# A change to a kernel

A Trainium2 kernel in raw Bass for eight cores. Each change is traced through the code before it is run; then its result is given, and at the end why.

## The inputs

From the reference program:

~~~python
kernel_name = 'mk_conv_preact_d2_conv_nchw256_b1e158'
_drawn_inputs = setup_inputs
def setup_inputs(seed: int = 0):
    np.random.seed(seed)
    _w = jnp.asarray
    def _rec_inputs():
        import jax
        import jax.numpy as jnp
        _gk = jax.random.key(seed)
        x = -0.000125 + 0.9999 * jax.random.normal(jax.random.fold_in(_gk, 1), (8, 256, 128, 128), jnp.float32)
        return x
    x = _rec_inputs()
    def _L0_conv_setup():
        import jax, jax.numpy as jnp
        import numpy as np
        HEADS = 4
        DIM_HEAD = 32
        EPS = 1e-05
        key = jax.random.key(seed)
        ks = jax.random.split(key, 4)
        B, dim, H, W = (8, 256, 128, 128)
        hidden = HEADS * DIM_HEAD
        x = jax.random.normal(ks[0], (B, dim, H, W), dtype=jnp.float32)
        qkv_w = jax.random.normal(ks[1], (3 * hidden, dim), dtype=jnp.float32) * (1.0 / np.sqrt(dim))
        conv_w = jax.random.normal(ks[2], (dim, hidden), dtype=jnp.float32) * (1.0 / np.sqrt(hidden))
        conv_b = jax.random.normal(ks[3], (dim,), dtype=jnp.float32) * 0.01
        gamma = jnp.ones((dim,), dtype=jnp.float32)
        beta = jnp.zeros((dim,), dtype=jnp.float32)
        return {'x': x, 'qkv_w': qkv_w, 'conv_w': conv_w, 'conv_b': conv_b, 'gamma': gamma, 'beta': beta}
    _L0_conv_all = _L0_conv_setup()
    _L0_conv_in = {k: v for k, v in _L0_conv_all.items() if k in ('qkv_w', 'conv_w', 'conv_b', 'gamma', 'beta', )}
    del _L0_conv_all
    def _L1_conv_setup():
        import jax, jax.numpy as jnp
        import numpy as np
        key = jax.random.key(seed)
        k1, k2, k3, k4 = jax.random.split(key, 4)
        B, C, O, H, W = (32, 256, 256, 56, 56)
        HID = max(C // 16, 8)
        x = jax.random.normal(k1, (B, C, H, W), dtype=jnp.float32)
        w_conv = jax.random.normal(k2, (O, C, 1, 1), dtype=jnp.float32) / np.sqrt(C)
        w_se1 = jax.random.normal(k3, (HID, C), dtype=jnp.float32) / np.sqrt(C)
        w_se_out = jax.random.normal(k4, (O * C, HID), dtype=jnp.float32) / np.sqrt(HID)
        return {'x': x, 'w_conv': w_conv, 'w_se1': w_se1, 'w_se_out': w_se_out}
    _L1_conv_all = _L1_conv_setup()
    _L1_conv_in = {k: v for k, v in _L1_conv_all.items() if k in ('w_conv', 'w_se1', 'w_se_out', )}
    del _L1_conv_all
    return {
        "x": x,
        "L0_conv_qkv_w": _L0_conv_in["qkv_w"],
        "L0_conv_conv_w": _L0_conv_in["conv_w"],
        "L0_conv_conv_b": _L0_conv_in["conv_b"],
        "L0_conv_gamma": _L0_conv_in["gamma"],
        "L0_conv_beta": _L0_conv_in["beta"],
        "L1_conv_w_conv": _L1_conv_in["w_conv"],
        "L1_conv_w_se1": _L1_conv_in["w_se1"],
        "L1_conv_w_se_out": _L1_conv_in["w_se_out"],
    }
def setup_inputs(seed=0):
    import zlib
    import numpy as np
    out = dict(_drawn_inputs(seed))
    spreads = {'L0_conv_gamma': (1.0, 0.6), 'L0_conv_beta': (0.0, 0.1)}
    factors = {'L0_conv_qkv_w': 8.0, 'L0_conv_conv_w': 8.0, 'L0_conv_conv_b': 8.0}
    for name, (base, spread) in spreads.items():
        noise = np.random.default_rng([zlib.crc32(name.encode()), seed]).standard_normal(out[name].shape)
        drawn = base * np.exp(spread * noise) if base else spread * noise
        out[name] = jnp.asarray(drawn.astype(out[name].dtype))
    for name, factor in factors.items():
        out[name] = (out[name] * factor).astype(out[name].dtype)
    return out
~~~

## The kernel

This version passes the check below. Parts that the changes do not touch are left out, as marked.

~~~python
import concourse.bass as bass
from concourse import mybir
from contextlib import ExitStack
F32 = mybir.dt.float32
F32R = mybir.dt.float32r
BF16 = mybir.dt.bfloat16
ALU = mybir.AluOpType
ACT = mybir.ActivationFunctionType
AXX = mybir.AxisListType.X
P = 128
HEADS, DH = 4, 32
HID = HEADS * DH
GC = 8
T = 512
NT = T // P
EPS = 1e-5
BIG = 3.0e38
PARTS = ((0, 0), (0, 1), (1, 0))
def block_program(nc, x, x_tok, qkv_t, conv_t, vecs_in, w1_t, se1_t, se_w, out):
    NCH = x.shape[0]
    NH = x.shape[2]
    N = NCH * T
    C = NH * P
    J = se1_t.shape[2]
    S1C = C + 2
    JS = P // J
    PAIRS = NCH // 2
    pieces = [(c, 2) for c in range(0, NCH - 8, 2)] + [(c, 1) for c in range(NCH - 8, NCH - 1)]
    q_dram = nc.dram_tensor("q_dram", (NCH, P, T), F32, kind="Internal").ap()
    se_dram = nc.dram_tensor("se_dram", (P, J // 2, C), F32, kind="Internal").ap()
    ctx = ExitStack()
    with ctx:
        def sb(name, shape, dtype=F32):
            return ctx.enter_context(nc.sbuf_tensor(name, shape, dtype))
        def sem(name):
            return ctx.enter_context(nc.semaphore(name))
# ... lines 37 to 46 left out
        WB = wT[:, :, 0:C]
# ... lines 48 to 61 left out
        WS = e_hl[:, :, :, :].rearrange("p t s c -> p (t s c)").rearrange("p (s h o) -> p s h o", s=2, h=NH)
        xhl = sb("xhl", [P, 2, 2, NH, T], F32R)
        qhl = sb("qhl", [P, 2, 2 * T], F32R)
        qhl_tok = qhl[:, :, :].rearrange("p u (t s c) -> p u t s c", t=NT, s=2)
        xt = sb("xt", [P, 2, NT * C])
        xt_v = xt[:, :, :].rearrange("p u (t c) -> p u t c", t=NT)
        xt_hl = sb("xt_hl", [P, NT, S1C + C], F32R)
# ... lines 69 to 77 left out
        MT = sb("MT", [P, C])
# ... lines 79 to 84 left out
        MOST = NCH - 10
        SIDE = [MOST + 2 * n for n in range(3)]
        side_mean, side_sq, side_dev, side_dd, side_d = (ctxm[:, n * len(SIDE):(n + 1) * len(SIDE)] for n in range(5))
        side_shift = ctxm[:, 32:34]
        MORE = MOST / (NCH - MOST)
# ... lines 90 to 92 left out
        DEVS, D2S, VS = (sm[:, n:n + 2, :] for n in (0, 4, 6))
        pz = bn[:, :, :, :].rearrange("p h c s -> p (h c s)")[:, 0:C]
        spread = pz[:, :].rearrange("p (h c) -> p h c", h=NH)
        bn_rest = bn[:, :, :, :].rearrange("p h c s -> p (h c s)")[:, C:]
        qs = bn_rest[:, 0:NCH]
        qinv = bn_rest[:, NCH:NCH + 2 * NT * HEADS].rearrange("p (u a) -> p u a", u=2)
        DV, NADSQ, ADSQ, DEVSQ, MEANX = NM, SVAR, D2, DEV, VAR1
        hid = convT[:, 0:4]
        sq_cols = [convT[:, 4 + NH * n:4 + NH * (n + 1)] for n in range(PAIRS)]
        se1R = gram[:, :].rearrange("p (h m) -> p h m", h=NH)
        weights = sT[:, 1, :]
        xt_flat = xt_hl[:, :, :].rearrange("p t c -> p (t c)")
        pair_slots = [xhl[:, 0, :, :, :],
                      xt_flat[:, 0:4 * T].rearrange("p (c s n) -> p c s n", c=2, s=2),
                      qhl[:, :, :].rearrange("p c (s n) -> p c s n", s=2)]
        q_pairs = [pair_slots[n % 3] for n in range(PAIRS)]
        raw_slots = [work[:, 2 * w * T:2 * (w + 1) * T].rearrange("p (c n) -> p c n", c=2) for w in (3, 0, 1)]
        raw_slots = [xt[:, 0, :].rearrange("p (c n) -> p c n", c=2), raw_slots[0],
                     xt[:, 1, :].rearrange("p (c n) -> p c n", c=2)] + raw_slots[1:]
        raw_slot = [n % 5 for n in range(PAIRS)]
        raw_use = [raw_slot[:n + 1].count(raw_slot[n]) for n in range(PAIRS)]
        q_raw = [raw_slots[raw_slot[n]] for n in range(PAIRS)]
        scratch = work[:, 4 * T:6 * T].bitcast(BF16).rearrange("p (c n) -> p c n", c=4)
        scratch_last = [wide[:, h * T:(h + 1) * T].bitcast(BF16).rearrange("p (c n) -> p c n", c=2) for h in range(NH)]
        se_0 = work[:, :].rearrange("p (j o) -> p j o", j=J)
        se_1 = [xhl[:, 1, :, :, :].rearrange("p s h n -> p (s h n)").bitcast(F32).rearrange("p (j o) -> p j o", j=J // 2),
                xt[:, :, :].rearrange("p u c -> p (u c)").rearrange("p (j o) -> p j o", j=J // 2)]
        def se_sb(h, j):
            return se_0[:, j, :] if h == 0 else se_1[j // (J // 2)][:, j % (J // 2), :]
        x1_first = xt_flat[:, 0:4 * T].rearrange("p (s h n) -> p s h n", s=2, h=NH)
        PS = ctx.enter_context(nc.psum_tensor("PS", [P, 8, T], F32))
        ps_k = [PS[:, 0, :], PS[:, 7, :]]
        ps_qc, ps_qt, ps_eT, ps_qT = PS[:, 1, :], PS[:, 2, :], PS[:, 3, :], PS[:, 4, :]
        ps_S, ps_gram = PS[:, 5, 0:S1C], PS[:, 6, 0:2 * HID]
        mix_ring = [PS[:, 2 * n:2 * n + 2, :] for n in range(4)]
        ring = [PS[:, n, :] for n in (4, 5, 6, 7)]
        ps_sT, ps_ctx = [PS[:, 3, 0:P], PS[:, 2, 0:P]], PS[:, 3, C:C + P]
        ps_mt, ps_gm = PS[:, 5, 0:C], PS[:, 3, 0:C]
        ps_wb = [PS[:, 2, 0:C], PS[:, 3, 0:C]]
        ps_gmean1, ps_dev1, ps_hid, ps_const = PS[:, 0, 0:NH], PS[:, 0, 8:8 + NH], PS[:, 0, 16:17], PS[:, 0, 24:24 + NH]
        ps_gvar1 = PS[:, 1, 0:NH]
        ps_gmean, ps_gvar = (PS[:, 4, n:n + NH] for n in (0, 8))
        ps_ymean, ps_yvar = PS[:, 4, 64:64 + NH], PS[:, 6, 2 * HID:2 * HID + NH]
        ps_ctxm = PS[:, 7, 0:P]
        ps_qbias, ps_vbias = PS[:, 4, 0:1], PS[:, 0, P:2 * P]
        x_in = [sem(f"x_in{n}") for n in range(len(pieces))]
        x_last = [sem(f"x_last{h}") for h in range(NH)]
        wqk_in, wc_in, w1_in, se1_in, vec_in = (sem(n) for n in ("wqk_in", "wc_in", "w1_in", "se1_in", "vec_in"))
        se_bounced, se_in = sem("se_bounced"), [sem(f"se_in{h}") for h in range(NH)]
        pool_step, consts = sem("pool_step"), sem("consts")
# ... lines 143 to 159 left out
        gram_ready, mu_ready, gm_ps, ymean_ps, pz_ready, yvar_ps, yvar_ready, a_ready = (
            sem(n) for n in ("gram_ready", "mu_ready", "gm_ps", "ymean_ps", "pz_ready", "yvar_ps", "yvar_ready", "a_ready"))
        q_in = [sem(f"q_in{n}") for n in range(5)]
        mixh_act, mixh_pool, mixl_ready = (sem(n) for n in ("mixh_act", "mixh_pool", "mixl_ready"))
        ring_full, ring_used, sq_done = sem("ring_full"), sem("ring_used"), sem("sq_done")
        mean1_ready, gmean1_ps, var1_ready, gvar1_ps, gvar1_ready, dev1_ready, vec1_ready = (
            sem(n) for n in ("mean1_ready", "gmean1_ps", "var1_ready", "gvar1_ps", "gvar1_ready", "dev1_ready", "vec1_ready"))
        se1r_ready, hidden_ps, hidden_exp, weights_ready = (sem(n) for n in ("se1r_ready", "hidden_ps", "hidden_exp", "weights_ready"))
        wb_ps, wb_ready, wsh_ready, ws_ready, const_ps = (
            sem(n) for n in ("wb_ps", "wb_ready", "wsh_ready", "ws_ready", "const_ps"))
        x1f_ready, x1h_ready, x1l_pool, x1l_dve, x1_used = (sem(n) for n in ("x1f_ready", "x1h_ready", "x1l_pool", "x1l_dve", "x1_used"))
        stored = sem("stored")
        SE_PIECES = 4
        SE_IN = [16 * 4, 16 * 3]
        MIXED = NH * PAIRS
        LOWS = PAIRS + 1
        WIDE = 5
        SQUARES = PAIRS - WIDE
        block = ctx.enter_context(nc.Block())
        def mix_high_ready(engine, n):
            engine.wait_ge(q_in[raw_slot[n]], 16 * raw_use[n])
            if n >= 3:
                engine.wait_ge(ring_full, NH * (n - 2))
            elif n == 0:
                engine.wait_ge(qc_ps, NCH - 1)
            elif n == 1:
                engine.wait_ge(S_ps, NCH)
            else:
                engine.wait_ge(gram_ps, NCH)
        @block.sync
        def _(sp):
            for n, (c, size) in enumerate(pieces):
                sp.dma_start(x_sb[:, c:c + size, :, :].rearrange("p c h n -> p c (h n)"),
                             x[c:c + size].rearrange("c p h n -> p c (h n)")).then_inc(x_in[n], 16)
                if n == 1:
                    sp.dma_start(wT[:, :, :], qkv_t).then_inc(wqk_in, 16)
            for h in range(NH):
                sp.dma_start(x_sb[:, NCH - 1, h, :], x[NCH - 1, :, h, :]).then_inc(x_last[h], 16)
            def load_tokens(g):
                u = g % 2
                if g >= 2:
                    sp.wait_ge(xtl_ready, g - 1)
                sp.dma_start(xt_v[:, u, :, :], x_tok[g]).then_inc(xt_in[u], 16)
            def spill(g):
                sp.wait_ge(qT_sb, g + 1)
                sp.dma_start(q_dram[g], qT[:, g % 2, :]).then_inc(q_st[g % 2], 16)
            def load_queries(n):
                if n >= 5:
                    sp.wait_ge(mixl_ready, n - 4 + LOWS - PAIRS)
                sp.dma_start(q_raw[n], q_dram[2 * n:2 * n + 2].rearrange("c p n -> p c n"))\
                  .then_inc(q_in[raw_slot[n]], 16)
            def load_se(h, k):
                js = slice(k * (J // SE_PIECES), (k + 1) * (J // SE_PIECES))
                dst = se_0 if h == 0 else xt[:, :, :].rearrange("p u c -> p (u c)").rearrange("p (j o) -> p j o", j=J // 2)
                off = 0 if h == 0 else J // 2
                sp.dma_start(dst[:, js.start - off:js.stop - off, :], se_w[h][:, js, :]).then_inc(se_in[h], 16)
            for h in range(NH):
                sp.wait_ge(x_last[h], 16)
            for g in range(2):
                load_tokens(g)
            sp.dma_start(convT[:, :], conv_t).then_inc(wc_in, 16)
            sp.dma_start(vecs[:, :, :], vecs_in).then_inc(vec_in, 16)
            sp.dma_start(w1T[:, :, :], w1_t).then_inc(w1_in, 16)
            sp.dma_start(se1T[:, :, :], se1_t).then_inc(se1_in, 16)
# ... lines 224 to 238 left out
            sp.wait_ge(eT_ps, NCH)
            load_queries(3)
            sp.wait_ge(ql_ready, NCH)
            sp.wait_ge(qT_ps, NCH)
            load_queries(4)
            spill(NCH - 1)
            for u in range(2):
                sp.wait_ge(q_st[u], 16 * (NCH // 2))
            sp.wait_ge(se_bounced, 16)
            sp.wait_ge(qc_ps, NCH)
            for n in range(5, PAIRS):
                load_queries(n)
                if n == 8:
                    sp.dma_start(se_1[0], se_dram).then_inc(se_in[1], 16)
            for low_of, h, k in ((11, 0, 3), (12, 1, 3), (13, 0, 0), (14, 0, 1), (15, 1, 2)):
                sp.wait_ge(mixl_ready, low_of + 1 + LOWS - PAIRS)
                load_se(h, k)
            sp.wait_ge(sq_done, NH * WIDE)
            load_se(0, 2)
            for n in range(NCH):
                if n < NCH - 1:
                    sp.wait_ge(ring_used, MIXED + NH * (n + 1))
                    sp.dma_start(out[n], x_sb[:, n, :, :]).then_inc(stored, 16)
                else:
                    for h in range(NH):
                        sp.wait_ge(ring_used, MIXED + NH * n + h + 1)
                        sp.dma_start(out[n, :, h, :], x_sb[:, n, h, :]).then_inc(stored, 16)
            sp.wait_ge(stored, 16 * (NCH - 1 + NH))
        @block.gpsimd
        def _(pool):
            gp = nc.gpsimd
            steps = [0]
            def step(ins):
                steps[0] += 1
                ins.then_inc(pool_step, 1)
                pool.wait_ge(pool_step, steps[0])
# ... lines 275 to 287 left out
            for g in range(2):
                pool.wait_ge(xh_ready, g + 1)
                gp.tensor_tensor(xhl[:, g, 1, :, :], x_sb[:, g, :, :], xhl[:, g, 0, :, :].bitcast(F32),
                                 ALU.subtract).then_inc(xl_ready, 1)
            halves = bn[:, 1, SIDE[0]:SIDE[0] + 2 * len(SIDE), :].rearrange("p (n c) (s k) -> p n (c s) k", c=2, k=3)
            step(gp.memset(halves[:, :, :, 0], T / 2.0))
            pool.wait_ge(shift_seen, 1)
            step(gp.tensor_scalar(side_shift[:, 0:1], bn[:, 1, 0, 1:2], 0.5, None, ALU.mult))
            pool.sem_inc(shift_ready, 1)
            pool.wait_ge(side_sums, len(SIDE))
            step(gp.tensor_tensor(side_dev, side_mean, bn[:, 1, 0, 1:2].to_broadcast([P, len(SIDE)]), ALU.subtract))
            step(gp.tensor_tensor(side_dd, side_dev, side_dev, ALU.mult))
            step(gp.tensor_scalar(side_d, side_dd, T / 2.0, None, ALU.mult))
            step(gp.tensor_tensor(halves[:, :, :, 2], side_sq[:, :, None].to_broadcast([P, len(SIDE), 4]),
                                  side_d[:, :, None].to_broadcast([P, len(SIDE), 4]), ALU.subtract))
            step(gp.tensor_copy(halves[:, :, :, 1], side_mean[:, :, None].to_broadcast([P, len(SIDE), 4])))
            pool.sem_inc(side_ready, 1)
            pool.wait_ge(xgvar_ready, 1)
            gp.tensor_tensor(RR, S1, powers[:, :], ALU.pow).then_inc(xdev_ready, 1)
            def low_tokens(g):
                pool.wait_ge(xth_ready, g + 1)
                gp.tensor_tensor(xt_hl[:, :, S1C:S1C + C], xt_v[:, g % 2, :, :], xt_hl[:, :, 0:C].bitcast(F32),
                                 ALU.subtract).then_inc(xtl_ready, 1)
            low_tokens(0)
            for g in range(NCH):
                u = g % 2
                pool.wait_ge(q_inv, g + 1)
                q4 = q_sb[:, u, :, :].rearrange("p (t e) d -> p t e d", e=HEADS)
                gp.tensor_tensor(q4, q4, qinv[:, u, :].rearrange("p (t e) -> p t e", e=HEADS)[:, :, :, None]
                                 .to_broadcast([P, NT, HEADS, DH]), ALU.mult).then_inc(qn_ready, 1)
                if g + 1 < NCH:
                    low_tokens(g + 1)
                pool.wait_ge(qh_ready, g + 1)
                gp.tensor_tensor(qhl_tok[:, u, :, 1, :], q_tok[:, u, :, :], qhl_tok[:, u, :, 0, :].bitcast(F32),
                                 ALU.subtract).then_inc(ql_ready, 1)
            def mix_high(n):
                mix_high_ready(pool, n)
                gp.tensor_copy(q_pairs[n][:, :, 0, :], q_raw[n]).then_inc(mixh_pool, 1)
            def mix_low(n):
                if n < 3:
                    pool.wait_ge(mixh_act, n + 1)
                elif n % 2 == 0:
                    pool.wait_ge(mixh_act, n // 2 + 2)
                else:
                    pool.wait_ge(mixh_pool, n // 2)
                for c in ((0, 1), (1, 2)) if n == 1 else ((0, 2),):
                    gp.tensor_tensor(q_pairs[n][:, c[0]:c[1], 1, :], q_raw[n][:, c[0]:c[1], :],
                                     q_pairs[n][:, c[0]:c[1], 0, :].bitcast(F32), ALU.subtract).then_inc(mixl_ready, 1)
                    if n == 1 and c[0] == 0:
                        pool.wait_ge(vec_in, 16)
                        pool.wait_ge(yvar_ready, 1)
                        step(gp.tensor_tensor(RS, VB, powers[:, :], ALU.pow))
                        gp.tensor_tensor(A, RS, vecs[:, 1, :], ALU.mult).then_inc(a_ready, 1)
            for n in range(3):
                mix_low(n)
            for n in range(3, PAIRS):
                if n % 2 == 1:
                    mix_high(n)
                mix_low(n)
            gp.tensor_tensor(AD, A, DELTA, ALU.mult)
            step(gp.tensor_tensor(TT, vecs[:, 0, :], DELTA, ALU.add))
            gp.tensor_tensor(MEANX, meanx[:, :], AD, ALU.add)
            gp.tensor_tensor(ADSQ, AD, AD, ALU.mult)
            step(gp.tensor_tensor(TT, vecs[:, 0, :], TT, ALU.subtract))
            gp.tensor_scalar(NADSQ, ADSQ, -1.0, None, ALU.mult)
            step(gp.tensor_tensor(CC, TT, A, ALU.mult))
            step(gp.tensor_tensor(CC, CC, vecs[:, 2, :], ALU.add))
            gp.tensor_tensor(MEAN1, CC, MEANX, ALU.add).then_inc(mean1_ready, 1)
            pool.wait_ge(se1_in, 16)
            gp.tensor_copy(se1R[:, :, :].rearrange("p h (j i) -> p (h j) i", i=JS),
                           se1T[:, :, :].rearrange("p h j -> p (h j)")[:, :, None].to_broadcast([P, NH * J, JS])).then_inc(se1r_ready, 1)
            pool.wait_ge(ring_full, NH * (PAIRS - 2))
            step(gp.tensor_copy(x1_first[:, 0, :, :], x_sb[:, 0, :, :]))
            gp.tensor_tensor(x1_first[:, 1, :, :], x_sb[:, 0, :, :], x1_first[:, 0, :, :].bitcast(F32),
                             ALU.subtract).then_inc(x1f_ready, 1)
            pool.wait_ge(gvar1_ready, 1)
# ... lines 364 to 366 left out
            def low(n, h):
                pool.wait_ge(x1h_ready, NH * (n - 1) + h + 1)
                b = (n + 1) % 2
                gp.tensor_tensor(xhl[:, b, 1, h, :], x_sb[:, n, h, :], xhl[:, b, 0, h, :].bitcast(F32),
                                 ALU.subtract).then_inc(x1l_pool, 1)
# ... lines 372 to 376 left out
        def _(act):
            sc = nc.scalar
            act.wait_ge(wqk_in, 16)
            act.wait_ge(consts, 1)
            sc.activation(sinv[:, :], ones[:, 0:1], ACT.Exp)
            sc.activation(xt_hl[:, :, C:S1C], ones[:, 0:NT * (S1C - C)].rearrange("p (t c) -> p t c", t=NT), ACT.Copy)
            def high(g):
                if g >= 2:
                    act.wait_ge(qc_ps, g - 1)
                sc.activation(xhl[:, g % 2, 0, :, :], x_sb[:, g, :, :], ACT.Copy).then_inc(xh_ready, 1)
            act.wait_ge(x_in[0], 16)
            for g in range(2):
                high(g)
            act.wait_ge(shift_ready, 1)
            for n, c in enumerate(SIDE):
                for k in range(2):
                    if c + k < NCH - 8:
                        act.wait_ge(x_in[(c + k) // 2], 16)
                    else:
                        act.wait_ge(x_in[(NCH - 8) // 2 + c + k - (NCH - 8)], 16)
                sc.activation(side_out[:, 2 * n, :, :], x_sb[:, c:c + 2, 1, :], ACT.Copy, scale=1.0 / (2 * T),
                              accum_out=side_mean[:, n:n + 1])
                sc.activation(side_out[:, 2 * n + 1, :, :], x_sb[:, c:c + 2, 1, :], ACT.Square, scale=-0.5,
                              bias=side_shift[:, 0:1], accum_out=side_sq[:, n:n + 1]).then_inc(side_sums, 1)
            act.wait_ge(xdev_ready, 1)
            for w in (1, 0):
                cols = slice(w * HID, (w + 1) * HID)
                for h in range(NH):
                    sc.activation(wqk[:, 0, h, cols], wT[:, h, cols], ACT.Copy, scale=RR[:, h:h + 1]).then_inc(wh_ready, 1)
            def exp_k(g):
                u = g % 2
                act.wait_ge(negmax_ready, g + 1)
                if g >= 2:
                    act.wait_ge(eT_ps, g - 1)
                sc.activation(e_k[:, u, :], ps_k[u], ACT.Exp, bias=shifts[:, (g + 1) % 3, 0:1]).then_inc(ek_ready, 1)
            def rescale(g):
                u = g % 2
                if g >= 2:
                    act.wait_ge(acc_done, g - 1)
                sc.activation(alpha[:, u:u + 1], shifts[:, g % 3, 0:1], ACT.Exp, scale=-1.0,
                              bias=shifts[:, (g + 1) % 3, 0:1]).then_inc(alpha_ready, 1)
            def copy_eT(g):
                act.wait_ge(eT_ps, g + 1)
                if g >= 1:
                    act.wait_ge(S_ps, g)
                sc.activation(e_hl[:, :, 0, :], ps_eT.rearrange("p (t c) -> p t c", t=NT), ACT.Copy).then_inc(eh_ready, 1)
            def high_tokens(g):
                act.wait_ge(xt_in[g % 2], 16 * (g // 2 + 1))
                if g >= 1:
                    act.wait_ge(S_ps, g)
                sc.activation(xt_hl[:, :, 0:C], xt_v[:, g % 2, :, :], ACT.Copy).then_inc(xth_ready, 1)
            def copy_qc(g):
                act.wait_ge(qc_ps, g + 1)
                if g >= 2:
                    act.wait_ge(qt_ps, g - 1)
                sc.activation(qc[:, g % 2, :], ps_qc, ACT.Identity, bias=qbias[:, 0:1]).then_inc(qc_sb, 1)
            def exp_q(g):
                act.wait_ge(q_shift, g + 1)
                sc.activation(q_sb[:, g % 2, :, :], q_sb[:, g % 2, :, :], ACT.Exp).then_inc(q_exp, 1)
            def high_q(g):
                act.wait_ge(qn_ready, g + 1)
                if g >= 2:
                    act.wait_ge(gram_ps, g - 1)
                sc.activation(qhl_tok[:, g % 2, :, 0, :], q_tok[:, g % 2, :, :], ACT.Copy).then_inc(qh_ready, 1)
            def copy_qT(g):
                act.wait_ge(qT_ps, g + 1)
                if g >= 2:
                    act.wait_ge(q_st[g % 2], 16 * (g // 2))
                sc.activation(qT[:, g % 2, :], ps_qT, ACT.Copy, accum_out=qs[:, g:g + 1]).then_inc(qT_sb, 1)
            high_tokens(0)
            act.wait_ge(qbias_ps, 1)
            sc.activation(qbias[:, :], ps_qbias, ACT.Copy).then_inc(qbias_ready, 1)
            for g in range(NCH + 1):
                if g >= 1:
# ... lines 451 to 456 left out
                    exp_k(g)
                    if g == 0:
                        act.wait_ge(qbias_ready, 1)
                    copy_qc(g)
                    rescale(g)
                if g == 1:
                    exp_q(0)
                if 1 <= g < NCH:
                    high_tokens(g)
                if g + 2 < NCH:
                    high(g + 2)
            act.wait_ge(vbias_ps, 1)
            sc.activation(vbias[:, :], ps_vbias, ACT.Copy).then_inc(vbias_ready, 1)
            def mix_high(n):
                mix_high_ready(act, n)
                sc.activation(q_pairs[n][:, :, 0, :], q_raw[n], ACT.Copy).then_inc(mixh_act, 1)
            mix_high(0)
            high_q(NCH - 1)
            act.wait_ge(sT_ps, 1)
            sc.activation(sT[:, 0, :], ps_sT[0], ACT.Copy, scale=RR[:, 0:1]).then_inc(sT_act, 1)
            copy_qT(NCH - 1)
            mix_high(1)
            act.wait_ge(mt_ps, 1)
            sc.activation(MT[:, :], ps_mt, ACT.Copy).then_inc(mt_ready, 1)
            sc.activation(MThl[:, 0, :], ps_mt, ACT.Copy).then_inc(mth_ready, 1)
            def squares(n, h):
                pairs = (2 * n, 2) if n < WIDE else (WIDE + n, 1)
                act.wait_ge(ring_used, NH * (sum(pairs) - 1) + h + 1)
                earlier = NH * n + h - (n > WIDE)
                if earlier >= 1:
                    act.wait_ge(sq_done, earlier)
                sc.activation(scratch if pairs[1] == 2 else scratch_last[h], x_sb[:, 2 * pairs[0]:2 * sum(pairs), h, :], ACT.Square,
                              scale=float(N) ** -0.5, bias=NB[:, h:h + 1], accum_out=sq_cols[n][:, h:h + 1]).then_inc(sq_done, 1)
            mix_high(2)
            mix_high(4)
            for u in range(2):
                act.wait_ge(q_st[u], 16 * (NCH // 2))
            for n in range(SQUARES):
                squares(n, 0)
                if 2 * n + 6 < PAIRS:
                    mix_high(2 * n + 6)
                squares(n, 1)
            def high_mixed(n):
                for h in range(NH):
                    if n == 1:
                        act.wait_ge(ring_full, MIXED)
                    elif n == 2:
                        act.wait_ge(wb_ps, NH)
                    elif h == 0:
                        act.wait_ge(x1_used, n - 2)
                    else:
                        act.wait_ge(ring_full, MIXED + NH * (n - 1))
                    sc.activation(xhl[:, (n + 1) % 2, 0, h, :], x_sb[:, n, h, :], ACT.Copy).then_inc(x1h_ready, 1)
            high_mixed(1)
            act.wait_ge(hidden_ps, 1)
            sc.activation(hid[:, 0:1], ps_hid, ACT.Exp, scale=-1.0).then_inc(hidden_exp, 1)
            for h in range(NH):
                act.wait_ge(wb_ps, h + 1)
                sc.activation(WS[:, 0, h, :], ps_wb[h], ACT.Copy, scale=R1[:, h:h + 1]).then_inc(wsh_ready, 1)
            for n in range(2, NCH):
                high_mixed(n)
        @block.tensor
        def _(pe):
            mm = nc.tensor.matmul
            transpose = nc.tensor.transpose
            pe.wait_ge(consts, 1)
            def warm(n, dst=ps_k[0]):
                for _ in range(n):
                    mm(dst[:, 0:P], ident[:, :], ident[:, :], start=True, stop=True)
            pe.wait_ge(xmost_ready, 1)
            mm(ps_gmean, group[:, :], CC, start=True, stop=False)
            pe.wait_ge(x_in[-1], 16)
            warm(10)
            pe.wait_ge(xstat_ready, 1)
            mm(ps_gmean, group[:, :], mv[:, 1, :, 0], start=False, stop=True).then_inc(xmean_ps, 1)
            warm(3)
            pe.wait_ge(xvar_ready, 1)
            for n in range(2):
                ins = mm(ps_gvar, group[:, :], VS[:, n, :], start=(n == 0), stop=(n == 1))
            ins.then_inc(xgvar_ps, 1)
            def project(dst, g, w):
                n = 0
                for h in range(NH):
                    if g == 0:
                        pe.wait_ge(wh_ready, NH * (1 - w) + h + 1)
                    for a, b in PARTS:
                        if g == 0 and a == 1:
                            pe.wait_ge(wl_ready, NH * (1 - w) + h + 1)
                        last = mm(dst, wqk[:, a, h, w * HID:(w + 1) * HID], xhl[:, g % 2, b, h, :],
                                  start=(n == 0), stop=(n == len(PARTS) * NH - 1))
                        n += 1
                return last
            def product_k(g):
                pe.wait_ge(xl_ready, g + 1)
                if g >= 2:
                    pe.wait_ge(ek_ready, g - 1)
                project(ps_k[g % 2], g, 1).then_inc(k_ps, 1)
            def product_q(g):
                if g >= 1:
                    pe.wait_ge(qc_sb, g)
                project(ps_qc, g, 0).then_inc(qc_ps, 1)
            def tokens_of(dst, src):
                for t in range(NT):
                    last = transpose(dst[:, t * P:(t + 1) * P], src[:, t * P:(t + 1) * P], ident[:, :])
                return last
            def transpose_k(g):
                pe.wait_ge(ek_ready, g + 1)
                if g >= 1:
                    pe.wait_ge(el_ready, g)
                tokens_of(ps_eT, e_k[:, g % 2, :]).then_inc(eT_ps, 1)
            def transpose_q(g):
                pe.wait_ge(qc_sb, g + 1)
                if g >= 1:
                    pe.wait_ge(q_shift, g)
                tokens_of(ps_qt, qc[:, g % 2, :]).then_inc(qt_ps, 1)
            def transpose_back(g):
                pe.wait_ge(qn_ready, g + 1)
                if g >= 1:
                    pe.wait_ge(qT_sb, g)
                for t in range(NT):
                    last = transpose(ps_qT[:, t * P:(t + 1) * P], q_tok[:, g % 2, t, :], ident[:, :])
                last.then_inc(qT_ps, 1)
            def product_S(g):
                pe.wait_ge(el_ready, g + 1)
                pe.wait_ge(xtl_ready, g + 1)
                if g >= 1:
                    pe.wait_ge(acc_done, g)
                for t in range(NT):
                    high, low = xt_hl[:, t, 0:S1C], xt_hl[:, t, S1C:S1C + C]
                    mm(ps_S, e_hl[:, t, 0, :], high, start=(t == 0), stop=False)
                    mm(ps_S[:, 0:C], e_hl[:, t, 0, :], low, start=False, stop=False)
                    last = mm(ps_S, e_hl[:, t, 1, :], high, start=False, stop=(t == NT - 1))
                last.then_inc(S_ps, 1)
            def gram_matrix(g):
                pe.wait_ge(ql_ready, g + 1)
                for t in range(NT):
                    last = mm(ps_gram, qhl_tok[:, g % 2, t, 0, :],
                              qhl_tok[:, g % 2, t, :, :].rearrange("p s c -> p (s c)"),
                              start=(g == 0 and t == 0), stop=(g == NCH - 1 and t == NT - 1))
                last.then_inc(gram_ps, 1)
            warm(6)
            for g in range(NCH):
# ... lines 599 to 601 left out
                if g == 0:
                    pe.wait_ge(mr_ready, 1)
                    for h in range(NH):
                        ins = mm(ps_qbias, wT[:, h, 0:HID], MR[:, h:h + 1], start=(h == 0), stop=(h == NH - 1))
                    ins.then_inc(qbias_ps, 1)
                if g >= 2:
# ... lines 608 to 622 left out
            for h in range(NH):
                ins = mm(ps_vbias, spread[:, h, :], wT[:, h, 2 * HID:3 * HID], start=(h == 0), stop=(h == NH - 1))
            ins.then_inc(vbias_ps, 1)
            product_S(NCH - 1)
# ... lines 627 to 630 left out
            ins.then_inc(sT_ps, 1)
            transpose_back(NCH - 1)
            pe.wait_ge(vbias_ready, 1)
            warm(1)
            pe.wait_ge(sT_act, 1)
            pe.wait_ge(sT_dve, 1)
            for h in range(NH):
                ins = mm(ps_ctx, sT[:, h, :], wT[:, h, 2 * HID:3 * HID], start=(h == 0), stop=(h == NH - 1))
            ins.then_inc(ctx_ps, 1)
            gram_matrix(NCH - 1)
            warm(1)
            pe.wait_ge(wc_in, 16)
            pe.wait_ge(ctxm_ready, 1)
            mm(ps_mt, ctxm[:, :], convT[:, :], start=True, stop=True).then_inc(mt_ps, 1)
            def mixed(n):
                pe.wait_ge(mixl_ready, n + 1 if n == 0 else n + 1 + LOWS - PAIRS)
                for h in range(NH):
                    if n >= 2:
                        pe.wait_ge(ring_used, NH * (n - 2) + h + 1)
                    for c in range(2):
                        for m, (a, b) in enumerate(PARTS):
                            last = mm(mix_ring[n % 2 * NH + h][:, c, :], MThl[:, a, h * P:(h + 1) * P],
                                      q_pairs[n][:, c, b, :], start=(m == 0), stop=(m == len(PARTS) - 1))
                    last.then_inc(ring_full, 1)
            pe.wait_ge(qc_sb, NCH)
            pe.wait_ge(q_shift, NCH)
            warm(2)
            pe.wait_ge(mt_ready, 1)
            pe.wait_ge(gram_ready, 1)
            mm(ps_gm, gram_q[:, :], MT[:, :], start=True, stop=True).then_inc(gm_ps, 1)
            pe.wait_ge(mu_ready, 1)
            for h in range(NH):
                ins = mm(ps_ymean[:, h:h + 1], MT[:, h * P:(h + 1) * P], mu[:, 1:2], start=True, stop=True)
            ins.then_inc(ymean_ps, 1)
            pe.wait_ge(pz_ready, 1)
            for h in range(NH):
                ins = mm(ps_yvar[:, h:h + 1], pz[:, h * P:(h + 1) * P], ones[:, 0:1], start=True, stop=True)
            ins.then_inc(yvar_ps, 1)
            for n in range(PAIRS):
                if n == 0:
                    pe.wait_ge(mtl_ready, 1)
# ... lines 672 to 675 left out
            pe.wait_ge(ring_used, MIXED - 3)
            mm(ps_gmean1, group[:, :], MEAN1, start=True, stop=True).then_inc(gmean1_ps, 1)
            mm(ps_gvar1, group[:, :], NADSQ, start=True, stop=False)
            pe.wait_ge(w1_in, 16)
            pe.wait_ge(ring_used, MIXED - 2)
            for h in range(NH):
                mm(ps_wb[h], ident[:, :], w1T[:, h, :], start=True, stop=False)
            for n in range(SQUARES):
                if n == SQUARES - 1:
                    pe.wait_ge(vec1_ready, 1)
                    mm(ps_gvar1, group[:, :], DEVSQ, start=False, stop=False)
                    pe.wait_ge(ring_used, MIXED)
                    warm(2, ring[3])
                pe.wait_ge(sq_done, NH * (n + 1))
                ins = mm(ps_gvar1, group[:, :], sq_cols[n], start=False, stop=(n == SQUARES - 1))
            ins.then_inc(gvar1_ps, 1)
            warm(2, ring[3])
            pe.wait_ge(se1r_ready, 1)
            pe.wait_ge(dev1_ready, 1)
            for h in range(NH):
                ins = mm(ps_hid, se1R[:, h, :], DV[:, h:h + 1], start=(h == 0), stop=(h == NH - 1))
            ins.then_inc(hidden_ps, 1)
            warm(1, ring[3])
            pe.wait_ge(weights_ready, 1)
            for h in range(NH):
                pe.wait_ge(se_in[h], SE_IN[h])
                for v in range(P // (4 * JS)):
                    for q in range(4):
                        ins = mm(ps_wb[h][32 * q:32 * (q + 1), :], weights[:, 32 * v:32 * (v + 1)],
                                 se_sb(h, 4 * q + v), start=False, stop=(v == 3))
                ins.then_inc(wb_ps, 1)
            for n in range(NCH):
                parts = x1_first if n == 0 else xhl[:, (n + 1) % 2, :, :, :]
                for o in range(NH):
                    pe.wait_ge(ring_used, MIXED + NH * (n - 2) + o + 1)
# ... lines 711 to 713 left out
                for h, o in order:
# ... lines 715 to 717 left out
                    elif h == 0 or n == 1:
                        pe.wait_ge(x1l_pool, n + (n > 1) + h)
                    else:
                        pe.wait_ge(x1l_dve, n - 1)
                    for m, (a, b) in enumerate(PARTS):
                        last = mm(ring[n % 2 * NH + o], WS[:, a, h, o * P:(o + 1) * P], parts[:, b, h, :],
                                  start=(h == 0 and m == 0), stop=(h == NH - 1 and m == len(PARTS) - 1))
                    if h == NH - 1:
                        last.then_inc(ring_full, 1)
                    elif o == NH - 1 and n > 0:
                        last.then_inc(x1_used, 1)
                if n == 0:
                    pe.wait_ge(wb_ready, NH)
# ... lines 731 to 736 left out
        def _(dve):
            v_ = nc.vector
            def low(g):
                dve.wait_ge(xh_ready, g + 1)
                v_.tensor_tensor(xhl[:, g % 2, 1, :, :], x_sb[:, g, :, :], xhl[:, g % 2, 0, :, :].bitcast(F32),
                                 ALU.subtract).then_inc(xl_ready, 1)
# ... lines 743 to 800 left out
            def maximum_k(g):
                u = g % 2
                dve.wait_ge(k_ps, g + 1)
                v_.tensor_reduce(shifts[:, g % 3, 1:2], ps_k[u], axis=AXX, op=ALU.max, negate=True)
                dve.drain()
                if g >= 2:
                    dve.wait_ge(alpha_ready, g - 1)
                v_.tensor_reduce(shifts[:, (g + 1) % 3, 0:1], shifts[:, g % 3, :], axis=AXX, op=ALU.min)\
                  .then_inc(negmax_ready, 1)
            def shift_q(g):
                u = g % 2
                dve.wait_ge(qt_ps, g + 1)
                q4 = ps_qt.rearrange("p (t e d) -> p t e d", t=NT, d=DH)
                qm4 = qm[:, :].rearrange("p (t e) -> p t e", e=HEADS)
                v_.tensor_reduce(qm4, q4, axis=AXX, op=ALU.max)
                dve.drain()
                if g >= 2:
                    dve.wait_ge(qT_ps, g - 1)
                    dve.wait_ge(ql_ready, g - 1)
                v_.tensor_tensor(q_sb[:, u, :, :].rearrange("p (t e) d -> p t e d", e=HEADS), q4,
                                 qm4[:, :, :, None].to_broadcast([P, NT, HEADS, DH]), ALU.subtract).then_inc(q_shift, 1)
            def sums_q(g):
                u = g % 2
                dve.wait_ge(q_exp, g + 1)
                v_.tensor_reduce(qsum[:, :], q_sb[:, u, :, :], axis=AXX, op=ALU.add)
                dve.drain()
                if g >= 2:
                    dve.wait_ge(qn_ready, g - 1)
                v_.reciprocal(qinv[:, u, :], qsum[:, :]).then_inc(q_inv, 1)
            def accumulate(g):
                u = g % 2
                dve.wait_ge(S_ps, g + 1)
                dve.wait_ge(alpha_ready, g + 1)
                v_.scalar_tensor_tensor(acc[:, :], acc[:, :], alpha[:, u:u + 1], ps_S, ALU.mult, ALU.add)\
                  .then_inc(acc_done, 1)
            def low_e(g):
                dve.wait_ge(eh_ready, g + 1)
                v_.tensor_tensor(e_hl[:, :, 1, :], ps_eT.rearrange("p (t c) -> p t c", t=NT),
                                 e_hl[:, :, 0, :].bitcast(F32), ALU.subtract).then_inc(el_ready, 1)
# ... lines 840 to 877 left out
            dve.wait_ge(gm_ps, 1)
            v_.scalar_tensor_tensor(pz[:, :], ps_gm, 1.0 / N, MT[:, :], ALU.mult, ALU.mult).then_inc(pz_ready, 1)
            dve.wait_ge(ymean_ps, 1)
            v_.tensor_copy(DELTA, ps_ymean)
# ... lines 882 to 890 left out
            def add_mixed(n):
                for h in range(NH):
                    dve.wait_ge(ring_full, NH * n + h + 1)
                    v_.scalar_tensor_tensor(x_sb[:, 2 * n:2 * n + 2, h, :], mix_ring[n % 2 * NH + h], A[:, h:h + 1],
                                            x_sb[:, 2 * n:2 * n + 2, h, :], ALU.mult, ALU.add).then_inc(ring_used, 1)
# ... lines 896 to 921 left out
            for n in range(NCH):
# ... lines 923 to 930 left out
                for o in range(NH):
                    dve.wait_ge(ring_full, MIXED + NH * n + o + 1)
                    v_.scalar_tensor_tensor(x_sb[:, n, o, :], ring[n % 2 * NH + o], DD[:, o:o + 1], x_sb[:, n, o, :],
                                            ALU.add, ALU.add).then_inc(ring_used, 1)
def kernel(x, L0_conv_qkv_w, L0_conv_conv_w, L0_conv_conv_b, L0_conv_gamma, L0_conv_beta,
# ... lines 936 to 940 left out
    B, C, H, W = x.shape
    N, NH = H * W, C // P
    NCH = N // T
# ... lines 944 to 946 left out
    J = np.asarray(L1_conv_w_se1).shape[0]
# ... lines 948 to 963 left out
    ins = [nc.dram_tensor(name, a.shape, mybir.dt.from_np(a.dtype), kind="ExternalInput").ap()
           for name, a in maps[0].items()]
    out = nc.dram_tensor("x2", maps[0]["x"].shape, F32, kind="ExternalOutput").ap()
# ... lines 967 to 971 left out
~~~

## The check

Each version is built for the chip and then run in the instruction-level simulator with its race detector on. The run must end, and the outputs must be finite and agree with the reference within bounds. A version can fail by a data race, a semaphore race, a deadlock, NaN or inf, wrong values, a read of memory that it has not written, or a refusal by the build. The simulator fills memory that was never written with NaN and refuses most reads of bytes that still belong to an earlier tile. The race detector takes semaphore waits and drains, with what follows from them, as order. Queue order serves between TensorE's matmuls and transposes, except in the row-tile case below; on another engine it does not order a compute instruction's write after an earlier compute instruction's read, whatever the distance. It also counts as data races, when nothing orders them, two engines on one PSUM bank and 32-partition quadrant, reads included; two matmuls from different row tiles of one tiling mode into one bank and quadrant; and two Pool instructions in which different Q7 cores both read or both write the same 16 partitions, the cores being counted from each operand's start partition. A wait on an engine's compute instruction covers its earlier compute instructions. Most reads of SBUF or PSUM bytes last written under another tensor's name are refused, padding included.

## Change 1, to the kernel above

~~~diff
--- before.py
+++ after.py
@@ -105,7 +105,9 @@
         pair_slots = [xhl[:, 0, :, :, :],
                       xt_flat[:, 0:4 * T].rearrange("p (c s n) -> p c s n", c=2, s=2),
                       qhl[:, :, :].rearrange("p c (s n) -> p c s n", s=2)]
-        q_pairs = [pair_slots[n % 3] for n in range(PAIRS)]
+        NATIVE = (5, 10)
+        SPLIT = [n for n in range(PAIRS) if n not in NATIVE]
+        q_pairs = [pair_slots[k % 3] for k in range(len(SPLIT))]
         raw_slots = [work[:, 2 * w * T:2 * (w + 1) * T].rearrange("p (c n) -> p c n", c=2) for w in (3, 0, 1)]
         raw_slots = [xt[:, 0, :].rearrange("p (c n) -> p c n", c=2), raw_slots[0],
                      xt[:, 1, :].rearrange("p (c n) -> p c n", c=2)] + raw_slots[1:]
@@ -119,7 +121,7 @@
                 xt[:, :, :].rearrange("p u c -> p (u c)").rearrange("p (j o) -> p j o", j=J // 2)]
         def se_sb(h, j):
             return se_0[:, j, :] if h == 0 else se_1[j // (J // 2)][:, j % (J // 2), :]
-        x1_first = xt_flat[:, 0:4 * T].rearrange("p (s h n) -> p s h n", s=2, h=NH)
+        x1_first = qhl[:, :, :].rearrange("p u n -> p (u n)").rearrange("p (s h n) -> p s h n", s=2, h=NH)
         PS = ctx.enter_context(nc.psum_tensor("PS", [P, 8, T], F32))
         ps_k = [PS[:, 0, :], PS[:, 7, :]]
         ps_qc, ps_qt, ps_eT, ps_qT = PS[:, 1, :], PS[:, 2, :], PS[:, 3, :], PS[:, 4, :]
@@ -172,14 +174,15 @@
         SE_PIECES = 4
         SE_IN = [16 * 4, 16 * 3]
         MIXED = NH * PAIRS
-        LOWS = PAIRS + 1
+        def lows(n):
+            return SPLIT.index(n) + 1 + (n >= 1)
         WIDE = 5
         SQUARES = PAIRS - WIDE
         block = ctx.enter_context(nc.Block())
         def mix_high_ready(engine, n):
-            engine.wait_ge(q_in[raw_slot[n]], 16 * raw_use[n])
+            engine.wait_ge(q_in[raw_slot[SPLIT[n]]], 16 * raw_use[SPLIT[n]])
             if n >= 3:
-                engine.wait_ge(ring_full, NH * (n - 2))
+                engine.wait_ge(ring_full, NH * (SPLIT[n - 3] + 1))
             elif n == 0:
                 engine.wait_ge(qc_ps, NCH - 1)
             elif n == 1:
@@ -205,7 +208,10 @@
                 sp.dma_start(q_dram[g], qT[:, g % 2, :]).then_inc(q_st[g % 2], 16)
             def load_queries(n):
                 if n >= 5:
-                    sp.wait_ge(mixl_ready, n - 4 + LOWS - PAIRS)
+                    if n - 5 in NATIVE:
+                        sp.wait_ge(ring_full, NH * (n - 4))
+                    else:
+                        sp.wait_ge(mixl_ready, lows(n - 5))
                 sp.dma_start(q_raw[n], q_dram[2 * n:2 * n + 2].rearrange("c p n -> p c n"))\
                   .then_inc(q_in[raw_slot[n]], 16)
             def load_se(h, k):
@@ -251,7 +257,7 @@
                 if n == 8:
                     sp.dma_start(se_1[0], se_dram).then_inc(se_in[1], 16)
             for low_of, h, k in ((11, 0, 3), (12, 1, 3), (13, 0, 0), (14, 0, 1), (15, 1, 2)):
-                sp.wait_ge(mixl_ready, low_of + 1 + LOWS - PAIRS)
+                sp.wait_ge(mixl_ready, lows(low_of))
                 load_se(h, k)
             sp.wait_ge(sq_done, NH * WIDE)
             load_se(0, 2)
@@ -322,7 +328,7 @@
                                  ALU.subtract).then_inc(ql_ready, 1)
             def mix_high(n):
                 mix_high_ready(pool, n)
-                gp.tensor_copy(q_pairs[n][:, :, 0, :], q_raw[n]).then_inc(mixh_pool, 1)
+                gp.tensor_copy(q_pairs[n][:, :, 0, :], q_raw[SPLIT[n]]).then_inc(mixh_pool, 1)
             def mix_low(n):
                 if n < 3:
                     pool.wait_ge(mixh_act, n + 1)
@@ -331,7 +337,7 @@
                 else:
                     pool.wait_ge(mixh_pool, n // 2)
                 for c in ((0, 1), (1, 2)) if n == 1 else ((0, 2),):
-                    gp.tensor_tensor(q_pairs[n][:, c[0]:c[1], 1, :], q_raw[n][:, c[0]:c[1], :],
+                    gp.tensor_tensor(q_pairs[n][:, c[0]:c[1], 1, :], q_raw[SPLIT[n]][:, c[0]:c[1], :],
                                      q_pairs[n][:, c[0]:c[1], 0, :].bitcast(F32), ALU.subtract).then_inc(mixl_ready, 1)
                     if n == 1 and c[0] == 0:
                         pool.wait_ge(vec_in, 16)
@@ -340,7 +346,7 @@
                         gp.tensor_tensor(A, RS, vecs[:, 1, :], ALU.mult).then_inc(a_ready, 1)
             for n in range(3):
                 mix_low(n)
-            for n in range(3, PAIRS):
+            for n in range(3, len(SPLIT)):
                 if n % 2 == 1:
                     mix_high(n)
                 mix_low(n)
@@ -469,7 +475,7 @@
             sc.activation(vbias[:, :], ps_vbias, ACT.Copy).then_inc(vbias_ready, 1)
             def mix_high(n):
                 mix_high_ready(act, n)
-                sc.activation(q_pairs[n][:, :, 0, :], q_raw[n], ACT.Copy).then_inc(mixh_act, 1)
+                sc.activation(q_pairs[n][:, :, 0, :], q_raw[SPLIT[n]], ACT.Copy).then_inc(mixh_act, 1)
             mix_high(0)
             high_q(NCH - 1)
             act.wait_ge(sT_ps, 1)
@@ -493,7 +499,7 @@
                 act.wait_ge(q_st[u], 16 * (NCH // 2))
             for n in range(SQUARES):
                 squares(n, 0)
-                if 2 * n + 6 < PAIRS:
+                if 2 * n + 6 < len(SPLIT):
                     mix_high(2 * n + 6)
                 squares(n, 1)
             def high_mixed(n):
@@ -643,14 +649,21 @@
             pe.wait_ge(ctxm_ready, 1)
             mm(ps_mt, ctxm[:, :], convT[:, :], start=True, stop=True).then_inc(mt_ps, 1)
             def mixed(n):
-                pe.wait_ge(mixl_ready, n + 1 if n == 0 else n + 1 + LOWS - PAIRS)
+                if n in NATIVE:
+                    pe.wait_ge(q_in[raw_slot[n]], 16 * raw_use[n])
+                else:
+                    pe.wait_ge(mixl_ready, lows(n))
                 for h in range(NH):
                     if n >= 2:
                         pe.wait_ge(ring_used, NH * (n - 2) + h + 1)
                     for c in range(2):
+                        if n in NATIVE:
+                            last = mm(mix_ring[n % 2 * NH + h][:, c, :], MT[:, h * P:(h + 1) * P], q_raw[n][:, c, :],
+                                      start=True, stop=True)
+                            continue
                         for m, (a, b) in enumerate(PARTS):
                             last = mm(mix_ring[n % 2 * NH + h][:, c, :], MThl[:, a, h * P:(h + 1) * P],
-                                      q_pairs[n][:, c, b, :], start=(m == 0), stop=(m == len(PARTS) - 1))
+                                      q_pairs[SPLIT.index(n)][:, c, b, :], start=(m == 0), stop=(m == len(PARTS) - 1))
                     last.then_inc(ring_full, 1)
             pe.wait_ge(qc_sb, NCH)
             pe.wait_ge(q_shift, NCH)
~~~

### Trace

**Step 1. The diff in order.** Sizes: N = 16384, T = 512, so NCH = 32; C = 256, NH = 2, PAIRS = 16, J = 16, SQUARES = 11.
- `NATIVE`, `SPLIT`, `q_pairs`: pairs 5 and 10 leave the split path. SPLIT = [0,1,2,3,4,6,7,8,9,11,12,13,14,15], 14 long; `q_pairs` is now indexed by position k, slot k % 3.
- `x1_first` moves from `xt_flat` to `qhl`.
- `LOWS` becomes `lows(n)`; `mix_high_ready` uses SPLIT for `q_in` and `ring_full`.
- `load_queries` waits on `ring_full` where the earlier tenant was native, else on `lows`.
- The `load_se` waits use `lows(low_of)`.
- Pool and Act `mix_high`, `mix_low` and their loops run over k.
- `mixed(n)`: native pairs wait on `q_in` and multiply `MT` by `q_raw[n]`, F32, one matmul per bank.

**Step 2. Do the low counts add up?** Pool increments `mixl_ready` once per k, twice at k = 1, giving 15 in all. lows(0) = 1, lows(1) = 3, lows(2) = 4, lows(4) = 6, lows(6) = 7, lows(9) = 10, lows(11) = 11, lows(15) = 13 + 1 + 1 = 15. Each equals the count after that pair's low, and the largest is reached.

**Step 3. High counts.** Act issues k = 0, 1, 2, 4, then `2 * n + 6 < len(SPLIT)` gives 6, 8, 10, 12. Pool's even `mix_low` waits for `n // 2 + 2`: k = 4 asks 4 and k = 4 is the fourth; k = 12 asks 8 and it is the eighth. Pool issues 3, 5, ..., 13; odd k asks n // 2: k = 3 asks 1, k = 13 asks 6. All agree.

**Step 4. Is a pair slot rewritten before the PE has read it?** k ≥ 3 waits `NH * (SPLIT[n - 3] + 1)`. k = 3 (pair 3) waits 2: pair 0 done. k = 5 (pair 6) waits 6: pair 2 done. k = 8 (pair 9) waits 2·(6+1) = 14: pair 6 done. k = 13 (pair 15) waits 2·(12+1) = 26: pair 12 done. `ring_full` rises by two for native pairs also, because `last.then_inc(ring_full, 1)` stands outside the `c` loop and the `continue` only skips inside it. The low half is written after a wait on the high, which carries the same order. The first three retain their old gates, and k = 0, 1, 2 are still pairs 0, 1, 2.

**Step 5. Raw slots and `q_in[0]`.** Raw slot n % 5: slot 0 (`xt[:, 0]`) has pairs 0, 5, 10, 15.
- Load 5 waits `mixl_ready` ≥ 1. The old constant was 2, which was one more than pair 0 produces. Is 1 enough? Low 0 has read the raw data, and Pool first waited `mixh_act` ≥ 1, so Act's read of it is past too.
- PE waits 16 · 2 = 32 for pair 5. Load 5 was issued only after the 16 of load 0 had been seen, so 32 has one source.
- Load 10: n - 5 = 5 is native, wait `ring_full` ≥ 12, the second increment of `mixed(5)`. The last matmul, h = 1 and c = 1, carries it, and the Trainium skill's TensorE page says matmuls finish in program order, so all four reads are over.
- Load 15 waits 22 = after `mixed(10)`, whose PE wait was 48. Pool's k = 13 then asks 64.
- Load 6 waits 3, load 11 waits lows(6) = 7, load 14 waits lows(9) = 10. Each low named is the last reader of its slot.
No wait can be filled by two loads in flight.

**Step 6. `load_se` destinations.** Piece (0,3) is `work` columns 3072 to 4096, raw slot 1, last tenant pair 11: wait lows(11) = 11. (1,3) is `xt[:, 1]`, pair 12. (0,0) and (0,1) are slots 3 and 4, pairs 13 and 14. (1,2) is `xt[:, 0]`, pair 15, count 15; the native read of pair 10 precedes load 15. Closed.

**Step 7. `x1_first` in `qhl`.** Shape: [P, 2, 1024] flattens to 2048 = 2·2·512, F32R as `xt_hl` was. Last tenants now: k = 11 is pair 13 in slot 2 (`qhl`), k = 12 is pair 14 in `xhl`, k = 13 is pair 15 in `xt_flat`. Staying in `xt_flat` would have collided with pair 15. Pool waits `ring_full` ≥ NH · (PAIRS - 2) = 28, the end of `mixed(13)`, so the move lands on a freed slot. `xhl[:, 0]`, held until `mixed(14)`, is next written by `high_mixed(1)` after `ring_full` ≥ MIXED = 32. `se_1[0]` lies in `xhl[:, 1]`, untouched by the pairs. The x data: `mixed(13)` waited `ring_used` to 24, so pair 0 was added. The wait of PE before chunk 0 is partly left out (lines 711 to 717); its name and count are unaltered.

**Step 8. The native matmul.** `MT[:, h*P:(h+1)*P]` is [128, 128] F32, `q_raw[n][:, c, :]` is [128, 512] F32 in `xt`, loaded under that name. Both operands share a dtype; the output is one 2 KiB bank, 512 columns, `start=True, stop=True`. PE has waited `mt_ready` before `ps_gm`, and Act writes `MT` before that increment. Printed lines write `MT` nowhere else. Value: split pairs sum three products of MT's high and low halves with q's; here the full-precision product, in F32, of the same quantities, before the same A scaling. The low halves are not needed. Banks: pair 5 uses rings 2 and 3, banks 4 to 7, after `ring_used` ≥ 2·3 + h + 1; pair 10 uses rings 0 and 1 after 16 + h + 1. DVE's read of the bank has ended in each case.

**Step 9. Can the queues lock?** SP stops at load 10 until `ring_full` 12; `mixed(5)` needs load 5 and pairs 0 to 4, all loaded. SP stops at load 15 until 22; pairs 6 to 10 need loads 6 to 10, earlier on SP. Load 11 needs low of pair 6, k = 5, gated by load 6 and `ring_full` 6.
Act: `squares(1,0)` needs `ring_used` 7 (pair 3, Pool's high); then k = 8 needs 14, pair 6, whose high is Pool's. `squares(2,0)` needs 11, native pair 5; k = 10 (pair 12) needs 2·(8+1) = 18, pair 8, k = 7, Pool's; pair 7 is k = 6, already issued. `squares(3,0)` needs 15, pair 7; k = 12 needs 24, pair 11, k = 9, Pool's. Before it on Pool is k = 8, issued. Each wait points backwards.

**Step 10. Leftover names.** All printed uses of `LOWS` are replaced. Unseen lines could hold another, but lines the change leaves alone cannot be judged here.

**Step 11. Weighing.** No fault was found. The riskiest new access is the PE's direct read of `xt[:, 0]` for pairs 5 and 10 against the next load; `sp.wait_ge(ring_full, NH * (n - 4))` closes it, and `ring_full` ≥ 28 closes the moved `x1_first`. The version is expected to pass, with doubt left only for unseen lines touching `MT` or `qhl`.

Verdict before the run: it passes the check (chance of passing: 88 in 100).

### Result

The version passed the check. It also gave the right result on a Trainium2 chip.

## Why change 1 passed

A near version failed with a data race:

~~~text
RaceCondition: Single-core race (core 0)
WRITE(xt_hl) without proper synchronization with prior op READ(xt_hl) which is PE instruction #1500, but this WRITE is only synchronized with PE instructions through #1479.
Prior Instruction I-3700 :  PE Matmult out=[dt.float32@PS_set+3072:[[4096, 128], [1, 512]]] in=[dt.float32r@xt_hl_set:[[2056, 128], [1, 512]], dt.float32r@wqk_set+384:[[1024, 128], [1, 128]]] start_tensor_calc=False stop_tensor_calc=True tile_size=(128, 128) tile_position=(0, 0) 
Current Instruction I-635 :  PL TensorCopy wait:S[ring_full]>=28 out=[dt.float32r@xt_hl_set:[[2056, 128], [1, 1024]]] in=[dt.float32@x_sb_set:[[32768, 128], [1, 1024]]]  update:S[pool_step]++1
~~~

From that version to this one:

~~~diff
--- before.py
+++ after.py
@@ -122,5 +122,5 @@
         def se_sb(h, j):
             return se_0[:, j, :] if h == 0 else se_1[j // (J // 2)][:, j % (J // 2), :]
-        x1_first = xt_flat[:, 0:4 * T].rearrange("p (s h n) -> p s h n", s=2, h=NH)
+        x1_first = qhl[:, :, :].rearrange("p u n -> p (u n)").rearrange("p (s h n) -> p s h n", s=2, h=NH)
         PS = ctx.enter_context(nc.psum_tensor("PS", [P, 8, T], F32))
         ps_k = [PS[:, 0, :], PS[:, 7, :]]
~~~

Skipping pairs 5 and 10 shifts the rotation: `SPLIT` has 14 entries, so pairs 13, 14 and 15 are k = 11, 12, 13 and land in slots 2, 0, 1, that is `qhl`, `xhl[:, 0]` and `xt_flat`. Before the change `n % 3` gave pair 13 slot 1, `xt_flat`, and pair 15 slot 0.

Pool fills `x1_first` after `pool.wait_ge(ring_full, NH * (PAIRS - 2))`, 28, which covers PE only to the end of `mixed(13)`. The buffer must therefore be pair 13's, and now that is `qhl`: `x1_first = qhl[:, :, :]...` keeps the old wait sufficient.

The near version left `x1_first` in `xt_flat`, pair 15's slot. Its message shows Pool's `TensorCopy` into `xt_hl` behind `S[ring_full]>=28`, ordered with PE through #1479, against PE #1500, which reads `xt_hl` and writes `PS_set+3072`, bank 6. From #1479 the count is 12 matmuls of `mixed(14)`, 6 for h = 0 of `mixed(15)` and the third of h = 1, c = 0: 21, hence #1500.

The rule, a write must be ordered after an earlier read, comes from the message; the slot arithmetic comes from the code. This version also gave the right result on a chip.

The trace in hindsight. Step 7 decided it: it put pair 13 in `qhl`, matched that with the wait for 28, and said that "Staying in `xt_flat` would have collided with pair 15", which is what the near version's message shows. 

Recounted and right: `lows(15)` = 15, the `q_in` counts 32, 48 and 64 of raw slot 0, `ring_full` 12 and 22 before loads 10 and 15, the Act and Pool high counts, and the `load_se` tenants.

Step 7 left the PE wait before chunk 0 partly to omitted lines, and step 10 left possible unseen uses of `LOWS`; the pass settles both for the build and this check. It also bears out the direct F32 product of step 8.

To carry over. When items drop out of a rotating-slot loop, recompute which slot each of the last items holds, and check that every later buffer laid over a slot still waits for that slot's new last reader.
